# A change to a kernel

A Trainium2 kernel in raw Bass. Each change is traced through the code before it is run; then its result is given, and at the end why.

## The inputs

From the reference program:

~~~python
kernel_name = 'mk_adaln_d1_jaxref_r8_610ca8'
~~~

The reference program's inputs, by name, type and shape:

~~~text
L0_attn_hidden_states: float32 [1, 1024, 512]
L0_attn_scales_q: float32 [4, 4096]
L0_attn_scales_k: float32 [4, 1024]
L0_attn_scales_v: float32 [4, 1024]
L0_attn_scales_o: float32 [32, 512]
L0_attn_qw_q: int32 [512, 4096]
L0_attn_qw_k: int32 [512, 1024]
L0_attn_qw_v: int32 [512, 1024]
L0_attn_qw_o: int32 [4096, 512]
L0_ffn_W_gate: float16 [1792, 512]
L0_ffn_W_up: float16 [1792, 512]
L0_ffn_W_down: float16 [512, 1792]
L0_c: float32 [1, 512]
L0_wmod: float32 [512, 3072]
~~~

## The kernel

This version passes the check below. Parts that the changes do not touch are left out, as marked.

~~~python
from contextlib import ExitStack
from concourse import mybir
ALU = mybir.AluOpType
ACT = mybir.ActivationFunctionType
AX = mybir.AxisListType
F32 = mybir.dt.float32
F32R = mybir.dt.float32r
BF16 = mybir.dt.bfloat16
F16 = mybir.dt.float16
I32 = mybir.dt.int32
P = 128
S, H = 1024, 512
NH, NKV, HD = 32, 8, 128
HPG = NH // NKV
M = 1792
KT = H // P
ST = S // P
QB = 512
NB = S // QB
TPB = QB // P
UNITS = NB * HPG
TILES = UNITS * TPB
# ... lines 23 to 27 left out
MT = M // P
# ... lines 29 to 31 left out
class Allocator:
    def __init__(self, nc, ctx):
        self.nc, self.ctx = nc, ctx
    def sbuf(self, name, shape, dt=F32):
        return self.ctx.enter_context(self.nc.sbuf_tensor(name, shape, dt))
    def sbuf_shared(self, name, shape, shared_shape=None):
        with self.nc.sbuf_tensor(name + "_place", shared_shape or shape, F32) as place:
            pass
        return self.sbuf(name, shape, F32R), place
    def psum(self, name, shape, dt=F32):
        return self.ctx.enter_context(self.nc.psum_tensor(name, shape, dt))
    def sem(self, name):
        return self.ctx.enter_context(self.nc.semaphore(name))
NU, NT = NKV * UNITS, NKV * TILES
AHEAD_Q = 3
# ... lines 47 to 59 left out
def all_outs():
    outs = []
    for n in range(NT):
        g, at = n // TILES, (n // TPB % UNITS, n % TPB)
        if g and at in OUT_EARLY:
            outs.append((n, TPB + OUT_EARLY.index(at)))
        if at in OUT_LATE:
            outs.append((n, OUT_LATE.index(at)))
    return outs
OUTS = all_outs()
# ... lines 70 to 74 left out
TURNS = {use: k for k, use in enumerate(all_turns())}
# ... lines 76 to 85 left out
def jobs_at(g, u):
    return [(g + LATER[kind], kind, h) for kind, h in JOBS_AT.get(u, ()) if g + LATER[kind] < NKV]
# ... lines 88 to 107 left out
for _job in JOBS_LIST:
    if _job[1] == "O":
        FULL_RANK[_job] = len(FULL_RANK)
    else:
# ... lines 112 to 118 stand in the diff
    ctx = ExitStack()
    with ctx:
        al = Allocator(nc, ctx)
        sbuf, psum, sem = al.sbuf, al.psum, al.sem
        cosT, sinT = sbuf("cosT", [P, S]), sbuf("sinT", [P, S])
        v_hi, v_lo = sbuf("v_hi", [P, ST, HD], F32R), sbuf("v_lo", [P, ST, HD], F32R)
# ... lines 125 to 127 left out
        wo_hi = [sbuf(f"wo_hi{h}", [P, H], F32R) for h in range(HPG)]
        wo_lo = [sbuf(f"wo_lo{h}", [P, H], F32R) for h in range(HPG)]
        w_int, w_scale = sbuf("w_int", [P, 2, H], I32), sbuf("w_scale", [P, H])
        w_full = sbuf("w_full", [P, H])
        s_cols = sbuf("s_cols", [P, KT, NKV * JOBS])
        qT_hi, qT_lo = sbuf("qT_hi", [P, 2, QB], F32R), sbuf("qT_lo", [P, 2, QB], F32R)
        q_raw = sbuf("q_raw", [P, 2, QB])
        k_sined, roped = sbuf("k_sined", [P, QB]), sbuf("roped", [P, QB])
        cosed, sined = gates[:, 0, :], gates[:, 1, :]
        probs = sbuf("probs", [P, 2, S])
        k_raw, v_raw = sbuf("k_raw", [P, NB, QB]), sbuf("v_raw", [P, NB, QB])
        (ctx_hi, w_shift), (ctx_lo, w_scale1) = (al.sbuf_shared(n, [P, HPG, QB]) for n in ("ctx_hi", "ctx_lo"))
        ctx_full = sbuf("ctx_full", [P, 2, QB])
        r_spread = z2
# ... lines 142 to 147 stand in the diff
        TURN, CTX, PROJ = [ps[:, 4, :], ps[:, 5, :]], ps[:, 6, :], ps[:, 7, :]
        KV_BANK = [ps[:, 1, :], ps[:, 3, :]]
        START_BANK = [ps[:, 0, :], ps[:, 1, :], ps[:, 2, :], ps[:, 6, :]]
        xn, s_rows = acc, k_sined
        mod1_rows = probs[:, 1, :].rearrange("p (a n) -> p a n", n=H)
        ln_stats, ln_mv, ln_var, ln_std, ln_rstd, ln_fix = columns
# ... lines 154 to 162 left out
        LAST_OUT = [TURN[0], TURN[1], PROJ, CTX]
        c_loaded, consts_loaded, tables_loaded = sem("c_loaded"), sem("consts_loaded"), sem("tables_loaded")
        shift_loaded, scale_loaded, s_rows_loaded = sem("shift_loaded"), sem("scale_loaded"), sem("s_rows_loaded")
        x_loaded = [sem(f"x_loaded{b}") for b in range(NB)]
        silu_done, ones_ready, s_turned, s_copied = (
            sem(n) for n in ("silu_done", "ones_ready", "s_turned", "s_copied"))
        shift_sums, scale_sums, mod1_ready, mod1_copied = (
            sem(n) for n in ("shift_sums", "scale_sums", "mod1_ready", "mod1_copied"))
        n1_stats, n1_aggr, n1_var, n1_std, n1_rstd, n1_xn, n1_turned = (
            sem("n1_" + n) for n in ("stats", "aggr", "var", "std", "rstd", "xn", "turned"))
        n1_z, n1_hi, n1_lo_even, n1_lo_odd = (sem("n1_" + n) for n in ("z", "hi", "lo_even", "lo_odd"))
        pT_zeroed, acc_zeroed = sem("pT_zeroed"), sem("acc_zeroed")
        w_loaded = [sem("w_loaded0"), sem("w_loaded1")]
        w_scale_loaded = sem("w_scale_loaded")
        w_cast, w_dequant, w_hi_done, w_lo_done = (sem(n) for n in ("w_cast", "w_dequant", "w_hi_done", "w_lo_done"))
        kv_quarter, kv_first, kv_sums = sem("kv_quarter"), sem("kv_first"), sem("kv_sums")
        k_swapped, q_swapped = sem("k_swapped"), sem("q_swapped")
        k_cos, k_sin, k_roped, k_hi_done, k_lo_done = (
            sem(n) for n in ("k_cos", "k_sin", "k_roped", "k_hi_done", "k_lo_done"))
        v_turned, v_hi_done, v_lo_done = sem("v_turned"), sem("v_hi_done"), sem("v_lo_done")
        q_quarter, q_first, q_sums = sem("q_quarter"), sem("q_first"), sem("q_sums")
        q_cos, q_sin, q_roped, q_hi_done, q_lo_done = (
            sem(n) for n in ("q_cos", "q_sin", "q_roped", "q_hi_done", "q_lo_done"))
# ... lines 186 to 191 stand in the diff
        mod2_loaded = [sem(f"mod2_loaded{kt}") for kt in range(KT)]
        mod2_sums, mod2_rows, mod2_steps = sem("mod2_sums"), sem("mod2_rows"), sem("mod2_steps")
        x_first_loaded, gates_copied = sem("x_first_loaded"), sem("gates_copied")
        residual_scaled, residual_added = sem("residual_scaled"), sem("residual_added")
        n2_stats, n2_aggr, n2_var, n2_std, n2_rstd, n2_xn, n2_turned = (
            sem("n2_" + n) for n in ("stats", "aggr", "var", "std", "rstd", "xn", "turned"))
        n2_z, n2_hi, n2_lo_even, n2_lo_odd = (sem("n2_" + n) for n in ("z", "hi", "lo_even", "lo_odd"))
# ... lines 199 to 217 left out
        def turned_parts(n, j0, nj):
            at, t = j0 + TPB * (1 - n // (HPG * TPB) % 2), n % TPB
# ... lines 220 to 230 left out
            return KV_BANK[1] if n % TILES < TILES // 2 and n // TILES + 1 < NKV else PROJ
        def pv_parts(n):
            unit, t = n // TPB - 1, n % TPB
            if unit < 0:
# ... lines 235 to 241 stand in the diff
            else:
                eng.wait_ge(q_sums, w * (KT - 1) + kt)
        def wait_kv_part(eng, g, item, kt):
            number = g * 2 * NB + item
# ... lines 246 to 265 left out
        def outs_upto(n):
            return sum(1 for k, _ in OUTS if k <= n)
        def split_slots(n):
            g, u, t, unit = place(n)
            at = {(3, 2): 0, (3, 3): 1, (4, 1): 2, (5, 1): 3, (7, 2): 4, (7, 3): 5}.get((u, t))
            if at is not None:
                return [g * UNITS + at]
            if g and (u, t) == (0, 1):
                return [g * UNITS - 2]
            if g and (u, t) == (1, 1):
                return [g * UNITS - 1]
            return []
# ... lines 278 to 288 left out
        def _(sp):
            def load_job(number):
# ... lines 291 to 294 left out
                sp.dma_start(w_int[:, slot, :], wjobs[g, JOB_ROW[kind] + h]).then_inc(w_loaded[slot], 16)
                if kind == "O":
                    if FULL_RANK[JOBS_LIST[number]]:
                        sp.wait_ge(w_dequant, FULL_RANK[JOBS_LIST[number]])
                    sp.dma_start(w_scale[:, :], sjobs[g, JWO + h].partition_broadcast(P)).then_inc(w_scale_loaded, 16)
            def wait_used(number):
                job = JOBS_LIST[number]
                if job[1] == "O":
                    sp.wait_ge(w_dequant, FULL_RANK[job] + 1)
                else:
                    sp.wait_ge(w_cast, CAST_RANK[job] + 1)
            def swap_halves(out, src, done):
                sp.dma_start(out[0:64, :], src[64:128, :]).then_inc(done, 16)
                sp.dma_start(out[64:128, :], src[0:64, :]).then_inc(done, 16)
            def k_swap(g, half):
                i = g * NB + half
                sp.wait_ge(kv_sums, (g * 2 * NB + half + 1) * (KT - 1))
                if i:
                    sp.wait_ge(k_roped, i)
                swap_halves(k_sined, k_raw[:, half, :], k_swapped)
            def q_swap(w):
                sp.wait_ge(q_sums, (w + 1) * (KT - 1))
                if w:
                    sp.wait_ge(q_roped, w)
                swap_halves(sined, q_raw[:, w % 2, :], q_swapped)
            def load_x(b, loaded):
                sp.dma_start(x[:, b * TPB:(b + 1) * TPB, :],
                             x_dram[b * QB:(b + 1) * QB, :].rearrange("(t p) n -> p t n", p=P)).then_inc(loaded[b], 16)
            def load_mod2(j, kt):
                col = MOD2[j][0]
                sp.dma_start(mod2_places[kt], wmod_dram[kt * P:(kt + 1) * P, col * H:(col + 1) * H])\
                    .then_inc(mod2_loaded[kt], 16)
            sp.dma_start(c_col[:, :], c_dram).then_inc(c_loaded, 16)
            for j, (w, loaded) in enumerate(((w_shift, shift_loaded), (w_scale1, scale_loaded))):
                sp.dma_start(w[:, :, :], wmod_dram[:, j * H:(j + 1) * H].rearrange("(t p) n -> p t n", p=P))\
                    .then_inc(loaded, 16)
            load_x(0, x_loaded)
            sp.dma_start(ident[:, :], ident_dram).then_inc(consts_loaded, 16)
            sp.dma_start(masks[:, :, :], masks_dram).then_inc(consts_loaded, 16)
            sp.dma_start(s_rows[0:NKV * JOBS, :], sjobs.rearrange("g k n -> (g k) n")).then_inc(s_rows_loaded, 16)
# ... lines 335 to 337 left out
            sp.dma_start(cosT[:, :], cos_dram).then_inc(tables_loaded, 16)
            sp.dma_start(sinT[:, :], sin_dram).then_inc(tables_loaded, 16)
# ... lines 340 to 348 left out
            q_swap(1)
            load_job(8)
            load_job(9)
            for n in range(NT):
# ... lines 353 to 360 stand in the diff
                            sp.wait_ge(mod2_sums, (j - 1) * KT + kt + 1)
                        elif kt == 0:
                            sp.wait_ge(scores_ready, TILES * (NKV - 1))
                        load_mod2(j, kt)
                for number in LOAD_AT.get(n, ()):
                    load_job(number)
                if n == NT - 2 * TPB:
                    sp.wait_ge(mod2_steps, 13)
                    sp.wait_ge(q_quarter, NU * KT)
                    for i in range(TPB):
                        sp.dma_start(x_first[i][:, :], x_dram[i * P:(i + 1) * P, :]).then_inc(x_first_loaded, 16)
            sp.wait_ge(side_done, 2 * NU)
            load_x(1, x_again)
            for s in range(2):
                sp.dma_start(raw[:, s, :], ffn_dram[s]).then_inc(raw_loaded[s], 16)
        @block.gpsimd
        def _(pool):
# ... lines 378 to 398 left out
            def k_sin_part(g, half):
                i = g * NB + half
                pool.wait_ge(k_swapped, 32 * (i + 1))
                pool.tensor_tensor(k_sined[:, :], k_sined[:, :], sinT[:, half_columns(half)], ALU.mult).then_inc(k_sin, 1)
# ... lines 403 to 407 left out
            def q_sin_part(w):
                pool.wait_ge(q_swapped, 32 * (w + 1))
                pool.tensor_tensor(sined, sined, sinT[:, q_columns(w)], ALU.mult).then_inc(q_sin, 1)
# ... lines 411 to 413 left out
                if w:
                    pool.wait_ge(q_lo_done, w)
                pool.tensor_tensor(roped[:, :], cosed, sined, ALU.add).then_inc(q_roped, 1)
            def q_lo_part(w):
# ... lines 418 to 423 stand in the diff
                                   ALU.subtract).then_inc(ctx_lo_done, 1)
            def residual(i):
                pool.wait_ge(out_added, len(OUTS) - TPB + i + 1)
                pool.tensor_tensor(acc[:, i, :], acc[:, i, :], gate_a, ALU.mult).then_inc(residual_scaled, 1)
# ... lines 428 to 452 left out
            q_sin_part(1)
            q_add(1)
            pool.memset(acc[:, :, :], 0.0).then_inc(acc_zeroed, 1)
            cast(JOBS_LIST[6])
# ... lines 457 to 472 stand in the diff
                elif job:
                    cast(job)
                if g == NKV - 1:
                    if (u, t) == (7, 0):
# ... lines 477 to 480 left out
                    if (u, t) == (7, 2):
                        residual(2)
                    if (u, t) == (7, 3):
                        residual(3)
# ... lines 485 to 490 stand in the diff
        @block.scalar
        def _(act):
            def wo_hi_part(job):
                g, _, h = job
                act.wait_ge(w_dequant, FULL_RANK[job] + 1)
                if g:
                    act.wait_ge(out_ready, outs_upto(g * TILES + 3 * TPB + 1))
                act.copy(wo_hi[h][:, :], w_full[:, :]).then_inc(w_hi_done, 1)
# ... lines 499 to 509 left out
            def q_hi(w):
                act.wait_ge(q_roped, w + 1)
                act.copy(qT_hi[:, w % 2, :], roped[:, :]).then_inc(q_hi_done, 1)
            def k_hi(g, half):
                act.wait_ge(k_roped, g * NB + half + 1)
                act.copy(kT_hi[:, half_of_keys(g, half)], k_raw[:, half, :]).then_inc(k_hi_done, 1)
            def v_hi_part(g, half):
                act.wait_ge(v_turned, g * NB + half + 1)
                act.copy(v_hi[:, half * TPB:(half + 1) * TPB, :].rearrange("p t d -> p (t d)"),
                         KV_BANK[1]).then_inc(v_hi_done, 1)
            def turn(n):
                unit, t = n // TPB, n % TPB
                if unit:
                    act.wait_ge(side_done, 2 * unit - 1 + t // 2)
                for c, (j0, nj) in enumerate(chunks_of(n)):
                    act.wait_ge(turn_ready, CHUNKS_UPTO[n] + c + 1)
                    act.copy(turned_parts(n, j0, nj)[0], chunk_view(n, c, nj)).then_inc(turn_hi, 1)
            def exponential(n):
                unit, t = n // TPB, n % TPB
# ... lines 529 to 538 stand in the diff
                if unit % HPG == 0 and unit:
                    g, u = unit // UNITS, unit % UNITS
                    act.wait_ge(out_ready, outs_upto(g * TILES + (u + 3) * TPB + 2))
                act.copy(ctx_hi[:, unit % HPG, :], ctx_full[:, unit % 2, :]).then_inc(ctx_hi_done, 1)
            def root(b):
# ... lines 544 to 546 left out
            def first_piece_hi(n):
                kt, c = piece_at(n)
                act.wait_ge(n1_z, n + 1)
                act.copy(hT_hi[:, kt, c], START_Z[n % KT]).then_inc(n1_hi, 1)
# ... lines 551 to 555 left out
            for kt in range(KT):
                turned = START_BANK[3][:, kt * rows:(kt + 1) * rows].rearrange("p (g k) -> p g k", k=JOBS)
                columns_out = s_cols[:, kt, :].rearrange("p (g k) -> p g k", k=JOBS)
                act.copy(columns_out[:, :, 0:JWQ], turned[:, :, 0:JWQ])
# ... lines 560 to 579 left out
            kv_first_part(0, 3, START_BANK[0])
            k_hi(0, 1)
            for n in range(NT):
                g, u, t, unit = place(n)
                if n >= 2:
# ... lines 585 to 592 stand in the diff
                        kv_first_part((n - 1) // TILES + 1, q // KT, KV_BANK[0])
                if t == 0 and unit + 1 < NU:
                    q_hi(unit + 1)
                if t == 1 and unit + AHEAD_Q < NU:
                    q_first_part(unit + AHEAD_Q, PROJ)
                if (u, t) == (3, 1) and g + 1 < NKV:
                    k_hi(g + 1, 0)
                if (u, t) == (0, 1) and g:
# ... lines 601 to 606 stand in the diff
            turn(NT - 2)
            ctx_hi_part(NU - 2)
            act.wait_ge(n2_var, 1)
            act.activation(ln_std[:, 0:TPB], ln_var[:, 0:TPB], ACT.Sqrt).then_inc(n2_std, 1)
            turn(NT - 1)
            r_copy(NU - 1)
            ctx_hi_part(NU - 1)
            for n in range(KT):
                act.wait_ge(n2_z, n + 1)
                act.copy(hT_hi[:, n, 0:QB], PIECE_Z[n]).then_inc(n2_hi, 1)
        @block.vector
        def _(dve):
            def dequant(job):
# ... lines 620 to 625 left out
                dve.scalar_tensor_tensor(out=w_full[:, :], in0=w_int[:, slot, :], scalar=-ZERO,
                                         in1=w_scale[:, :], op0=ALU.add, op1=ALU.mult).then_inc(w_dequant, 1)
            def q_sum(w, kt, bank):
                dve.wait_ge(q_quarter, w * KT + kt + 1)
                wait_q_part(dve, w, kt - 1)
                dve.scalar_tensor_tensor(out=q_raw[:, w % 2, :], in0=bank, scalar=q_scale(w, kt), in1=q_raw[:, w % 2, :],
                                         op0=ALU.mult, op1=ALU.add).then_inc(q_sums, 1)
            def kv_sum(g, item, kt, bank):
                dve.wait_ge(kv_quarter, (g * 2 * NB + item) * KT + kt + 1)
                wait_kv_part(dve, g, item, kt - 1)
                dve.scalar_tensor_tensor(out=kv_raw(item), in0=bank, scalar=kv_scale(g, item, kt), in1=kv_raw(item),
                                         op0=ALU.mult, op1=ALU.add).then_inc(kv_sums, 1)
            def q_cos_part(w):
                dve.wait_ge(q_sums, (w + 1) * (KT - 1))
                if w:
                    dve.wait_ge(q_roped, w)
                dve.tensor_tensor(cosed, q_raw[:, w % 2, :], cosT[:, q_columns(w)], ALU.mult).then_inc(q_cos, 1)
            def k_cos_part(g, half):
                dve.wait_ge(k_swapped, 32 * (g * NB + half + 1))
                dve.tensor_tensor(k_raw[:, half, :], k_raw[:, half, :], cosT[:, half_columns(half)],
                                  ALU.mult).then_inc(k_cos, 1)
# ... lines 647 to 656 left out
            def turn(n):
                for c, (j0, nj) in enumerate(chunks_of(n)):
                    hi, lo = turned_parts(n, j0, nj)
                    dve.wait_ge(turn_hi, CHUNKS_UPTO[n] + c + 1)
                    dve.tensor_tensor(lo, chunk_view(n, c, nj), f32(hi), ALU.subtract).then_inc(turn_lo, 1)
            def minimum(n):
                dve.wait_ge(scores_ready, n + 1)
                view = scores_view(n)
                dve.tensor_reduce(neg_max[:, n % 2:n % 2 + 1], view, AX.XY if len(view.shape) == 3 else AX.X,
# ... lines 666 to 679 stand in the diff
                if number == 0:
                    dve.wait_ge(acc_zeroed, 1)
                dve.tensor_tensor(acc[:, tile, :], src, acc[:, tile, :], ALU.add).then_inc(out_added, 1)
            def weigh(rows, kt, total, sums, count):
                if kt == 0:
                    dve.tensor_scalar(total, rows, c_silu[:, kt:kt + 1], None, ALU.mult).then_inc(sums, 1)
                else:
                    dve.wait_ge(sums, count)
                    dve.scalar_tensor_tensor(out=total, in0=rows, scalar=c_silu[:, kt:kt + 1], in1=total,
                                             op0=ALU.mult, op1=ALU.add).then_inc(sums, 1)
# ... lines 690 to 694 left out
            def gate_parts(j):
# ... lines 696 to 700 left out
                dve.tensor_scalar(work_a[:, :], rows, 0.0, 2.0, ALU.is_ge, ALU.mult).then_inc(mod2_steps, 1)
                dve.tensor_scalar(work_b[:, :], rows, -1.0, None, ALU.mult).then_inc(mod2_steps, 1)
            def gate_value(j):
# ... lines 704 to 708 left out
                dve.scalar_tensor_tensor(out=(gate_a, gate_b)[j], in0=work_a[:, :], scalar=-1.0, in1=work_b[:, :],
                                         op0=ALU.add, op1=ALU.mult).then_inc(mod2_steps, 1)
            def column_parts():
                every = ident[:, :].unsqueeze(1).to_broadcast([P, KT, P])
                for j, work in enumerate((work_a, work_b)):
# ... lines 714 to 716 left out
                    dve.tensor_tensor(work[:, :].rearrange("p (t n) -> p t n", n=P),
                                      MOD2_ROWS[j].rearrange("p (t n) -> p t n", n=P), every,
                                      ALU.mult).then_inc(mod2_steps, 1)
            def column_values():
                dve.wait_ge(mod2_steps, 10)
                dve.tensor_reduce(mod_cols[:, 2 * KT:3 * KT], work_a[:, :].rearrange("p (t n) -> p t n", n=P), AX.X,
# ... lines 723 to 726 left out
                dve.tensor_scalar(mod_cols[:, 3 * KT:4 * KT], mod_sum[:, :], 1.0, None, ALU.add).then_inc(mod2_steps, 1)
# ... lines 728 to 730 left out
            def mod2_work(u, t):
                if u < 2:
                    mod2_sum(u, t)
                elif u == 2:
                    for kt in {1: (0, 1), 2: (2,), 3: (3,)}.get(t, ()):
                        mod2_sum(2, kt)
                elif u == 3 and t < 2:
# ... lines 738 to 741 left out
                elif (u, t) == (3, 1):
                    gate_value(0)
                    gate_parts(1)
                elif (u, t) == (3, 2):
                    gate_value(1)
                elif (u, t) == (3, 3):
                    column_parts()
                elif (u, t) == (4, 0):
                    column_values()
                elif (u, t) == (7, 2):
                    second_stats(0)
                    second_stats(1)
                elif (u, t) == (7, 3):
                    second_stats(2)
            def tokens_first():
# ... lines 757 to 761 left out
                dve.tensor_tensor(fix, rstd, rstd, ALU.mult).then_inc(n2_rstd, 1)
                dve.wait_ge(n2_rstd, 2)
                dve.tensor_tensor(fix, fix, var, ALU.mult).then_inc(n2_rstd, 1)
                dve.wait_ge(n2_rstd, 3)
                dve.tensor_scalar(fix, fix, -0.5, 1.5, ALU.mult, ALU.add).then_inc(n2_rstd, 1)
                dve.wait_ge(n2_rstd, 4)
                dve.tensor_tensor(rstd, rstd, fix, ALU.mult).then_inc(n2_rstd, 1)
                dve.wait_ge(n2_rstd, 5)
                for i in range(TPB):
                    dve.tensor_scalar(xn_first[i], acc[:, i, :], ln_mv[:, i, 0:1], ln_rstd[:, i:i + 1],
                                      ALU.subtract, ALU.mult).then_inc(n2_xn, 1)
            def piece_z(n):
                dve.wait_ge(n2_turned, n + 1)
                dve.tensor_scalar(PIECE_Z[n], ps[:, n, :], mod_cols[:, 3 * KT + n:3 * KT + n + 1],
                                  mod_cols[:, 2 * KT + n:2 * KT + n + 1], ALU.mult, ALU.add).then_inc(n2_z, 1)
# ... lines 777 to 786 left out
            def tokens(b):
# ... lines 788 to 792 left out
                dve.tensor_tensor(fix, rstd, rstd, ALU.mult).then_inc(n1_rstd, 1)
                dve.wait_ge(n1_rstd, step + 2)
                dve.tensor_tensor(fix, fix, var, ALU.mult).then_inc(n1_rstd, 1)
                dve.wait_ge(n1_rstd, step + 3)
                dve.tensor_scalar(fix, fix, -0.5, 1.5, ALU.mult, ALU.add).then_inc(n1_rstd, 1)
                dve.wait_ge(n1_rstd, step + 4)
                dve.tensor_tensor(rstd, rstd, fix, ALU.mult).then_inc(n1_rstd, 1)
                dve.wait_ge(n1_rstd, step + 5)
                for i in range(b * TPB, (b + 1) * TPB):
                    dve.tensor_scalar(xn[:, i, :], x[:, i, :], ln_mv[:, i, 0:1], ln_rstd[:, i:i + 1],
                                      ALU.subtract, ALU.mult).then_inc(n1_xn, 1)
            def first_piece_z(n):
# ... lines 805 to 811 left out
                dve.tensor_scalar(START_Z[kt], PIECES[kt], mod1[:, KT + kt:KT + kt + 1], mod1[:, kt:kt + 1],
                                  ALU.mult, ALU.add).then_inc(n1_z, 1)
# ... lines 814 to 858 left out
            outs = {n: (number, tile) for number, (n, tile) in enumerate(OUTS)}
            for n in range(NT):
                g, u, t, unit = place(n)
                minimum(n)
                w, kt = (n - 1) // TPB + AHEAD_Q, (n - 1) % TPB
                summed = n and kt and w < NU
                late_out = n - 1 in outs and out_bank(n - 1) is PROJ
# ... lines 866 to 873 left out
                for q in kv_quarters(n - 1) if n else []:
                    if q % KT:
                        kv_sum((n - 1) // TILES + 1, q // KT, q % KT, KV_BANK[q % 2])
                if n - 1 in outs:
# ... lines 878 to 885 stand in the diff
                    k_cos_part(g + 1, u - 1)
                if (u, t) == (3, 2) and g + 1 < NKV:
                    k_lo_part(g + 1, 0)
                if (u, t) == (0, 2) and g:
# ... lines 890 to 895 left out
            recip(NU - 1)
# ... lines 897 to 905 left out
            ctx_scale(NU - 1)
            piece_z(0)
            dve.wait_ge(ctx_hi_done, NU)
            dve.wait_ge(ctx_lo_done, NU - 1)
            dve.tensor_tensor(ctx_lo[:, HPG - 1, :], ctx_full[:, 1, :], f32(ctx_hi[:, HPG - 1, :]),
                              ALU.subtract).then_inc(ctx_lo_done, 1)
# ... lines 912 to 916 left out
            for i in range(TPB):
                out_add(len(OUTS) + i, TPB + i, LAST_OUT[i])
        @block.tensor
        def _(pe):
# ... lines 921 to 924 left out
            def scores(n):
# ... lines 926 to 940 left out
                for k, (c0, c1) in enumerate(chunks):
# ... lines 942 to 948 left out
            def turn(n):
                pe.wait_ge(probs_ready, n + 1)
                for c, (j0, nj) in enumerate(chunks_of(n)):
                    wait_turn_bank(pe, n, c)
                    bank = turn_bank(n, c)
                    for j in range(nj):
                        mm = pe.transpose(bank[:, j * P:(j + 1) * P], probs[:, n % 2, (j0 + j) * P:(j0 + j + 1) * P],
# ... lines 956 to 969 stand in the diff
                mm.then_inc(r_turned, 1)
            def turn_values(g, half):
                item = g * 2 * NB + NB + half
                pe.wait_ge(kv_sums, (item + 1) * (KT - 1))
                if g + 1 < NKV:
                    wait_kv_part(pe, g + 1, half, 3 - 2 * half)
                elif half:
# ... lines 977 to 979 left out
                mm.then_inc(v_turned, 1)
            def times_v(unit, side, j0, j1):
                g, b = unit // UNITS, unit % UNITS // HPG
                pe.wait_ge(turn_lo, CHUNKS_UPTO[unit * TPB + 2 * side + 2])
# ... lines 984 to 990 stand in the diff
                    at = j + TPB * (1 - b)
                    pe.matmul(CTX[:, c], v_hi[:, j, :], pT_hi[:, at, c], start=(j == 0), stop=False)
                    pe.matmul(CTX[:, c], v_hi[:, j, :], pT_lo[:, at, c], start=False, stop=False)
                    mm = pe.matmul(CTX[:, c], v_lo[:, j, :], pT_hi[:, at, c], start=False, stop=(j == tiles - 1))
                if j1 == tiles:
                    mm.then_inc(side_done, 1)
            def kv_quarter_part(g, q):
# ... lines 998 to 1000 left out
                elif q in (5, 7):
                    pe.wait_ge(v_lo_done, (g - 1) * NB + (q - 3) // 2)
                elif q in (9, 11, 13, 15) and g > 1:
                    pe.wait_ge(out_added, outs_upto((g - 1) * TILES + q - 2))
                else:
                    wait_kv_part(pe, g, (q - 2) // KT, (q - 2) % KT)
                wait_weight(pe, (g, "KV"[item // NB], 0))
                quarter(KV_BANK[q % 2], (wk, wv)[item // NB], item % NB, kt, kv_quarter)
            def q_quarter_part(n):
# ... lines 1010 to 1017 stand in the diff
                    wait_q_part(pe, (n - 1) // TPB + AHEAD_Q, (n - 1) % TPB)
                wait_weight(pe, (w // UNITS, "Q", w % HPG))
                quarter(PROJ, wq[w % HPG], w % UNITS // HPG, t, q_quarter)
            def project_out(i, out):
# ... lines 1022 to 1067 left out
            for k, (kind, number) in enumerate(start):
# ... lines 1069 to 1087 left out
            outs = dict(OUTS)
# ... lines 1089 to 1091 left out
            for n in range(NT):
                g, u, t, unit = place(n)
                if n + 1 < NT:
                    scores(n + 1)
                w = unit + AHEAD_Q
                late_out = n in outs and out_bank(n) is PROJ
                if w < NU and late_out:
# ... lines 1099 to 1107 stand in the diff
                for q in kv_quarters(n):
                    kv_quarter_part(g + 1, q)
                if (u, t) in ((0, 3), (1, 1)):
                    turn_values(g, u)
                if n in outs:
                    if not late_out:
                        wait_kv_part(pe, g + 1, n % TILES // KT, n % TILES % KT)
                    elif w < NU:
                        wait_q_part(pe, w, t)
# ... lines 1117 to 1123 stand in the diff
                            wait_weight(pe, (g, "O", HPG - 1))
                    project_out(outs[n], out_bank(n))
                if g == NKV - 1 and (u, t) in ((2, 2), (3, 2)):
                    for j in range(2):
# ... lines 1128 to 1130 left out
                        pe.matmul(MOD2_ROWS[j], ones[:, 0:1].to_broadcast([P, P]), MOD2[2 * (u - 2) + j][1],
                                  start=True, stop=True).then_inc(mod2_rows, 1)
            turn(NT - 1)
            turn_recips(NU - 1)
            times_v(NU - 1, 0, 0, 6)
            times_v(NU - 1, 1, 0, 8)
            pe.wait_ge(n2_xn, TPB)
            for n in range(KT):
                for i in range(TPB):
# ... lines 1140 to 1146 stand in the diff
                project_out(TPB + i, LAST_OUT[i])
STEPS = NB * MT
TURN_AFTER = (9, 10)
def slot_uses():
# ... lines 1151 to 1157 left out
def ffn_phase(nc, hT_hi, hT_lo, x, x_in, xn, z, columns, mod_cols, gates, ident, raw, loaded, x_again, ffn_dram, out_dram):
    ctx = ExitStack()
    with ctx:
        al = Allocator(nc, ctx)
        sbuf, psum, sem = al.sbuf, al.psum, (lambda n: al.sem("ffn_" + n))
        w_gu = [sbuf(f"ffn_w_gu{s}", [P, 2 * KT, P], F32R) for s in range(2)]
        w_down = [sbuf(f"ffn_w_down{s}", [P, H], F32R) for s in range(2)]
        gated, mid = sbuf("ffn_gated", [P, 2, QB]), sbuf("ffn_mid", [P, 2, QB])
        mid_hi = [sbuf(f"ffn_mid_hi{s}", [P, QB], F32R) for s in range(2)]
        mid_lo = [sbuf(f"ffn_mid_lo{s}", [P, QB], F32R) for s in range(2)]
        fin = sbuf("ffn_fin", [P, TPB, H])
        ps = psum("ffn_ps", [P, 8, 512])
        gu_cast, down_cast, gate_up, silued, product, hi_done, lo_done, down = (
            sem(n) for n in ("gu_cast", "down_cast", "gate_up", "silued", "product", "hi_done", "lo_done", "down"))
        scaled, pool_added, dve_added, stored = sem("scaled"), sem("pool_added"), sem("dve_added"), sem("stored")
        last_down = sem("last_down")
        residual_scaled, residual_added = sem("residual_scaled"), sem("residual_added")
        n2_stats, n2_aggr, n2_var, n2_std, n2_rstd, n2_xn, n2_turned, n2_z, n2_hi, n2_lo = (
            sem("n2_" + n) for n in ("stats", "aggr", "var", "std", "rstd", "xn", "turned", "z", "hi", "lo"))
        ln_stats, ln_mv, ln_var, ln_std, ln_rstd, ln_fix = columns
        half, tiles, cols = slice(TPB, ST), range(TPB, ST), slice(QB, S)
# ... lines 1179 to 1186 left out
        def _(sp):
            for m in range(2, STEPS):
                sp.wait_ge(down_cast, m - 1)
                sp.dma_start(raw[:, m % 2, :], ffn_dram[m % MT]).then_inc(loaded[m % 2], 16)
            for i in range(ST):
                if i in DVE_ADDS:
                    sp.wait_ge(dve_added, DVE_ADDS.index(i) + 1)
                else:
                    sp.wait_ge(pool_added, i + 1)
                sp.dma_start(out_dram[i * P:(i + 1) * P, :], x[:, i, :]).then_inc(stored, 16)
            sp.wait_ge(stored, 16 * ST)
        @block.gpsimd
        def _(pool):
            for k, i in enumerate(tiles):
                pool.tensor_tensor(x[:, i, :], x[:, i, :], gates[:, 0, :], ALU.mult).then_inc(residual_scaled, 1)
                pool.wait_ge(residual_scaled, k + 1)
                if k == 0:
                    pool.wait_ge(x_again[1], 16)
# ... lines 1205 to 1214 left out
        def _(act):
            for m in range(STEPS):
# ... lines 1217 to 1220 left out
                act.copy(mid_hi[s][:, :], mid[:, s, :]).then_inc(hi_done, 1)
# ... lines 1222 to 1224 left out
                if m in TURN_AFTER:
                    for k in range(2):
# ... lines 1227 to 1230 left out
                        act.activation(z[:, n % 2, :], piece(n), ACT.Identity, bias=mod_cols[:, 2 * KT + n:2 * KT + n + 1],
                                       scale=mod_cols[:, 3 * KT + n:3 * KT + n + 1]).then_inc(n2_z, 1)
                        act.wait_ge(n2_z, n + 1)
                        act.copy(hT_hi[:, n, cols], z[:, n % 2, :]).then_inc(n2_hi, 1)
        @block.vector
        def _(dve):
            def cast_gu(m):
                dve.wait_ge(loaded[m % 2], (m // 2 + 1) * 16)
                dve.tensor_copy(w_gu[m % 2][:, :, :].rearrange("p a n -> p (a n)"),
                                raw[:, m % 2, 0:2 * H]).then_inc(gu_cast, 1)
            def cast_down(m):
                dve.tensor_copy(w_down[m % 2][:, :], raw[:, m % 2, 2 * H:3 * H]).then_inc(down_cast, 1)
            def second_norm(m):
# ... lines 1244 to 1247 left out
                if m == TPB + 1:
                    for k, i in enumerate(tiles):
# ... lines 1250 to 1253 left out
                if m == 7:
# ... lines 1255 to 1258 left out
                    dve.tensor_tensor(fix, rstd, rstd, ALU.mult).then_inc(n2_rstd, 1)
                    dve.wait_ge(n2_rstd, 2)
                    dve.tensor_tensor(fix, fix, var, ALU.mult).then_inc(n2_rstd, 1)
                    dve.wait_ge(n2_rstd, 3)
                    dve.tensor_scalar(fix, fix, -0.5, 1.5, ALU.mult, ALU.add).then_inc(n2_rstd, 1)
                    dve.wait_ge(n2_rstd, 4)
                    dve.tensor_tensor(rstd, rstd, fix, ALU.mult).then_inc(n2_rstd, 1)
                if m in (7, 8):
                    dve.wait_ge(n2_rstd, 5)
                    for i in (TPB + 2 * (m - 7), TPB + 2 * (m - 7) + 1):
                        dve.tensor_scalar(xn[:, i, :], x[:, i, :], ln_mv[:, i, 0:1], ln_rstd[:, i:i + 1],
                                          ALU.subtract, ALU.mult).then_inc(n2_xn, 1)
# ... lines 1271 to 1273 left out
            for m in range(STEPS):
                b, s, slot = m // MT, m % 2, slot_of("step", m)
                dve.wait_ge(silued, m + 1)
                dve.tensor_tensor(mid[:, s, :], gated[:, s, :], ps[:, 2 * slot + 1, :], ALU.mult).then_inc(product, 1)
# ... lines 1278 to 1287 left out
                if m == MT - 1:
                    dve.wait_ge(down, MT)
                    for t in range(TPB):
                        dve.tensor_tensor(fin[:, t, :], ps[:, 4 + t, :], gates[:, 1, :], ALU.mult).then_inc(scaled, 1)
            dve.wait_ge(pool_added, TPB)
            for t in range(TPB):
                dve.wait_ge(last_down, t + 1)
                dve.tensor_tensor(fin[:, t, :], ps[:, 4 + t, :], gates[:, 1, :], ALU.mult).then_inc(scaled, 1)
# ... lines 1296 to 1299 left out
        def _(pe):
# ... lines 1301 to 1322 left out
            def project_down(m):
                s, first, last = m % 2, m % MT == 0, m % MT == MT - 1
# ... lines 1325 to 1327 left out
                for t in range(TPB):
                    q = slice(t * P, (t + 1) * P)
                    pe.matmul(ps[:, 4 + t, :], mid_hi[s][:, q], w_down[s][:, :], start=first, stop=False)
# ... lines 1331 to 1335 left out
            def turn(p):
# ... lines 1337 to 1339 left out
                for n in (2 * p, 2 * p + 1):
                    for k, i in enumerate(tiles):
# ... lines 1342 to 1353 left out
def build(nc, x, wmod, c, wjobs, sjobs, ffn, cos, sin, ident_dram, masks_dram, r_scratch, out):
    ctx = ExitStack()
    with ctx:
        al = Allocator(nc, ctx)
        hT_hi, hT_lo = al.sbuf("hT_hi", [P, KT, S], F32R), al.sbuf("hT_lo", [P, KT, S], F32R)
        acc = al.sbuf("acc", [P, ST, H])
        ident = al.sbuf("ident", [P, P])
        masks = al.sbuf("masks", [P, 2, P], BF16)
        mod_cols = al.sbuf("mod_cols", [P, 4 * KT])
        gates, z2 = al.sbuf("gates", [P, 2, H]), al.sbuf("z2", [P, 2, QB])
        (pT_hi, x_place), (pT_lo, xn2) = al.sbuf_shared("pT_hi", [P, ST, QB]), al.sbuf_shared("pT_lo", [P, ST, QB])
        with nc.sbuf_tensor("raw", [P, 2, 3 * H], F16) as raw:
            pass
        kT_parts = [al.sbuf_shared(n, [P, 3 * QB]) for n in ("kT_hi", "kT_lo")]
        columns = [al.sbuf("ln_" + n, [P, ST, k] if k else [P, ST])
                   for n, k in (("stats", 6), ("mv", 2), ("var", 0), ("std", 0), ("rstd", 0), ("fix", 0))]
# ... lines 1370 to 1376 stand in the diff
           L0_attn_qw_q, L0_attn_qw_k, L0_attn_qw_v, L0_attn_qw_o, L0_ffn_W_gate, L0_ffn_W_up, L0_ffn_W_down,
           L0_c, L0_wmod):
    import numpy as np
    import concourse.bacc as bacc
# ... lines 1381 to 1390 left out
    wjobs = jobs(by_head(array(L0_attn_qw_k), NKV), by_head(array(L0_attn_qw_v), NKV),
                 by_head(array(L0_attn_qw_q), NH), array(L0_attn_qw_o).reshape(NH, HD, H))
    sjobs = jobs(scale_by_head(array(L0_attn_scales_k), NKV), scale_by_head(array(L0_attn_scales_v), NKV),
# ... lines 1394 to 1396 left out
    ffn = np.ascontiguousarray(np.concatenate(
# ... lines 1398 to 1401 left out
    cos = np.ascontiguousarray(np.concatenate([np.cos(angle), np.cos(angle)], axis=1).T.astype(np.float32))
    sin = np.ascontiguousarray(np.concatenate([-np.sin(angle), np.sin(angle)], axis=1).T.astype(np.float32))
# ... lines 1404 to 1407 left out
    arrays = {"x": array(L0_attn_hidden_states)[0], "wmod": array(L0_wmod),
              "c": np.ascontiguousarray(array(L0_c).reshape(KT, P).T), "wjobs": wjobs, "sjobs": sjobs,
              "ffn": ffn, "cos": cos, "sin": sin, "ident": np.eye(P, dtype=np.float32), "masks": masks}
# ... lines 1411 to 1413 left out
    r_scratch = nc.dram_tensor("r_scratch", (2, QB), F32, kind="Internal").ap()
    out = nc.dram_tensor("out", (S, H), F32, kind="ExternalOutput").ap()
    build(nc, aps["x"], aps["wmod"], aps["c"], aps["wjobs"], aps["sjobs"], aps["ffn"], aps["cos"], aps["sin"],
          aps["ident"], aps["masks"], r_scratch, out)
    r = run_bass_kernel_spmd(nc, [{"in_" + n: a for n, a in arrays.items()}], core_ids=[0])
    return r.results[0]["out"].reshape(1, S, H)
~~~

## The check

Each version is built for the chip and then run in the instruction-level simulator with its race detector on. The run must end, and the outputs must be finite and agree with the reference within bounds. A version can fail by a data race, a semaphore race, a deadlock, NaN or inf, wrong values, a read of memory that it has not written, or a refusal by the build. The simulator fills memory that was never written with NaN and refuses most reads of bytes that still belong to an earlier tile. The race detector takes semaphore waits and drains, with what follows from them, as order. Queue order serves between TensorE's matmuls and transposes, except in the row-tile case below; on another engine it does not order a compute instruction's write after an earlier compute instruction's read, whatever the distance. It also counts as data races, when nothing orders them, two engines on one PSUM bank and 32-partition quadrant, reads included; two matmuls from different row tiles of one tiling mode into one bank and quadrant; and two Pool instructions in which different Q7 cores both read or both write the same 16 partitions, the cores being counted from each operand's start partition. A wait on an engine's compute instruction covers its earlier compute instructions. Most reads of SBUF or PSUM bytes last written under another tensor's name are refused, padding included.

## Change 1, to the kernel above

~~~diff
--- before.py
+++ after.py
@@ -112,7 +112,7 @@
         CAST_RANK[_job] = len(CAST_RANK)
 JOB_ROW = {"K": JWK, "V": JWV, "Q": JWQ, "O": JWO}
 def attention_phase(nc, hT_hi, hT_lo, acc, ident, masks, kT_parts, pT_hi, pT_lo, x, z2, gates, mod_cols, raw,
-                    columns, x_again, raw_loaded, ffn_dram, x_dram, wmod_dram, c_dram,
+                    columns, x_again, raw_loaded, r_scratch, ffn_dram, x_dram, wmod_dram, c_dram,
                     wjobs, sjobs, cos_dram, sin_dram, ident_dram, masks_dram):
     (kT_hi, kT_hi_place), (kT_lo, kT_lo_place) = kT_parts
     identb, maskb = masks[:, 0, :], masks[:, 1, :]
@@ -142,6 +142,7 @@
         neg_max = sbuf("neg_max", [P, 2])
         mod_sum = sbuf("mod_sum", [P, KT])
         row_sum, row_recip = sbuf("row_sum", [P, 2, TPB]), sbuf("row_recip", [P, 2, TPB])
+        recip_blocks = sbuf("recip_blocks", [P, TPB, 32])
         c_col, c_silu, ones = sbuf("c_col", [P, KT]), sbuf("c_silu", [P, KT]), sbuf("ones", [P, 1])
         mod1 = sbuf("mod1", [P, 2 * KT])
         ps = psum("ps", [P, 8, 512])
@@ -186,6 +187,8 @@
         scores_ready, min_ready, probs_ready = sem("scores_ready"), sem("min_ready"), sem("probs_ready")
         turn_ready, turn_hi, turn_lo = sem("turn_ready"), sem("turn_hi"), sem("turn_lo")
         recip_ready, r_turned, r_copied = sem("recip_ready"), sem("r_turned"), sem("r_copied")
+        blocks_turned, r_stored, r_loaded, ctx_copied = (
+            sem(n) for n in ("blocks_turned", "r_stored", "r_loaded", "ctx_copied"))
         side_done, ctx_scaled, ctx_hi_done, ctx_lo_done = (
             sem(n) for n in ("side_done", "ctx_scaled", "ctx_hi_done", "ctx_lo_done"))
         out_ready, out_added = sem("out_ready"), sem("out_added")
@@ -235,7 +238,7 @@
                 return []
             half = TPB if unit % UNITS >= HPG else 2
             first = 0 if unit % UNITS else 1
-            return {first: [(0, 0, 2 * half - 2)], 2: [(1, 0, half), (1, half, 2 * half)]}.get(t, [])
+            return {first: [(0, 0, 2 * half - 2)], 2: [(1, 0, 2 * half)]}.get(t, [])
         def wait_q_part(eng, w, kt):
             if kt == 0:
                 eng.wait_ge(q_first, w + 1)
@@ -353,8 +356,18 @@
                 g, u, t, unit = place(n)
                 if t == 0 and u in (1, 2) and g + 1 < NKV:
                     k_swap(g + 1, u - 1)
+                if t == 1 and unit:
+                    sp.wait_ge(blocks_turned, unit)
+                    sp.dma_start(r_scratch[(unit - 1) % 2].rearrange("(t a q) -> a t q", t=TPB, q=32),
+                                 recip_blocks[0:P:32, :, :]).then_inc(r_stored, 16)
                 if t == 1 and unit + 2 < NU:
                     q_swap(unit + 2)
+                if t == 2 and unit:
+                    sp.wait_ge(r_stored, 16 * unit)
+                    if unit >= 3:
+                        sp.wait_ge(ctx_scaled, unit - 2)
+                    sp.dma_start(r_spread[:, (unit - 1) % 2, :], r_scratch[(unit - 1) % 2].partition_broadcast(P))\
+                        .then_inc(r_loaded, 16)
                 if g == NKV - 1:
                     for j, kt in MOD2_LOADS.get(n % TILES, ()):
                         if j:
@@ -418,6 +431,11 @@
                 pool.wait_ge(q_hi_done, w + 1)
                 pool.tensor_tensor(qT_lo[:, w % 2, :], roped[:, :], f32(qT_hi[:, w % 2, :]),
                                    ALU.subtract).then_inc(q_lo_done, 1)
+            def ctx_scale(unit):
+                pool.wait_ge(ctx_copied, unit + 1)
+                pool.wait_ge(r_loaded, 16 * (unit + 1))
+                pool.tensor_tensor(ctx_full[:, unit % 2, :], ctx_full[:, unit % 2, :], r_spread[:, unit % 2, :],
+                                   ALU.mult).then_inc(ctx_scaled, 1)
             def ctx_lo_part(unit):
                 pool.wait_ge(ctx_hi_done, unit + 1)
                 pool.tensor_tensor(ctx_lo[:, unit % HPG, :], ctx_full[:, unit % 2, :], f32(ctx_hi[:, unit % HPG, :]),
@@ -457,16 +475,22 @@
             cast(JOBS_LIST[7])
             for n in range(NT):
                 g, u, t, unit = place(n)
+                if t == 0 and unit >= 2:
+                    ctx_scale(unit - 2)
                 if t == 1 and unit + 1 < NU:
                     q_lo_part(unit + 1)
+                if t == 2:
+                    for w in split_slots(n):
+                        ctx_lo_part(w)
                 if t == 2 and unit + 2 < NU:
                     q_sin_part(unit + 2)
                     q_add(unit + 2)
                 if t == 1 and u in (1, 2) and g + 1 < NKV:
                     k_sin_part(g + 1, u - 1)
                     k_add(g + 1, u - 1)
-                for w in split_slots(n):
-                    ctx_lo_part(w)
+                if t != 2:
+                    for w in split_slots(n):
+                        ctx_lo_part(w)
                 job = job_at(n)
                 if job and job[1] == "O":
                     wo_lo_part(job)
@@ -485,6 +509,7 @@
                         pool.wait_ge(q_roped, NU)
                         for j, gate in enumerate((gate_a, gate_b)):
                             pool.tensor_copy(gates[:, j, :], gate).then_inc(gates_copied, 1)
+            ctx_scale(NU - 2)
             ctx_lo_part(NU - 2)
             piece_lo(pool, 0, n2_lo_even)
             piece_lo(pool, 2, n2_lo_even)
@@ -529,10 +554,14 @@
                 act.wait_ge(min_ready, n + 1)
                 act.activation(probs_view(n), scores_view(n), ACT.Exp, bias=neg_max[:, n % 2:n % 2 + 1], scale=-1.0,
                                accum_out=row_sum[:, unit % 2, t:t + 1]).then_inc(probs_ready, 1)
+            def ctx_copy(unit):
+                act.wait_ge(side_done, 2 * (unit + 1))
+                if unit >= 2:
+                    act.wait_ge(ctx_lo_done, unit - 1)
+                act.copy(ctx_full[:, unit % 2, :], CTX).then_inc(ctx_copied, 1)
             def r_copy(unit):
-                act.wait_ge(r_turned, unit + 1)
-                if unit >= 2:
-                    act.wait_ge(ctx_scaled, unit - 1)
+                act.wait_ge(r_turned, 1)
+                act.wait_ge(ctx_scaled, unit - 1)
                 act.copy(r_spread[:, unit % 2, :], PROJ).then_inc(r_copied, 1)
             def ctx_hi_part(unit):
                 act.wait_ge(ctx_scaled, unit + 1)
@@ -585,8 +614,6 @@
                     turn(n - 2)
                 if (u, t) in ((1, 0), (1, 2)):
                     v_hi_part(g, t // 2)
-                if t == 3 and unit:
-                    r_copy(unit - 1)
                 exponential(n)
                 for q in kv_quarters(n - 1) if n else []:
                     if q % KT == 0:
@@ -601,6 +628,8 @@
                     k_hi(g, 1)
                 for w in split_slots(n):
                     ctx_hi_part(w)
+                if t == 3 and unit:
+                    ctx_copy(unit - 1)
                 job = job_at(n)
                 if job and job[1] == "O":
                     wo_hi_part(job)
@@ -666,14 +695,17 @@
                                   ALU.min).then_inc(min_ready, 1)
             def recip(unit):
                 dve.wait_ge(probs_ready, (unit + 1) * TPB)
-                if unit >= 2:
-                    dve.wait_ge(r_turned, unit - 1)
                 dve.reciprocal(row_recip[:, unit % 2, :], row_sum[:, unit % 2, :]).then_inc(recip_ready, 1)
+            def recip_turn(unit):
+                if unit:
+                    dve.wait_ge(r_stored, 16 * unit)
+                dve.wait_ge(recip_ready, unit + 1)
+                dve.transpose(recip_blocks[:, :, :].rearrange("p t q -> p (t q)"),
+                              row_recip[:, unit % 2, :].unsqueeze(2).to_broadcast([P, TPB, 32])).then_inc(blocks_turned, 1)
             def ctx_scale(unit):
                 dve.wait_ge(side_done, 2 * (unit + 1))
-                dve.wait_ge(r_copied, unit + 1)
-                if unit >= 2:
-                    dve.wait_ge(ctx_lo_done, unit - 1)
+                dve.wait_ge(r_copied, 1)
+                dve.wait_ge(ctx_lo_done, unit - 1)
                 dve.tensor_tensor(ctx_full[:, unit % 2, :], CTX, r_spread[:, unit % 2, :], ALU.mult).then_inc(ctx_scaled, 1)
             def out_add(number, tile, src):
                 dve.wait_ge(out_ready, number + 1)
@@ -878,8 +910,7 @@
                     out_add(*outs[n - 1], out_bank(n - 1))
                 if t == 0 and unit:
                     recip(unit - 1)
-                if t == 3 and unit:
-                    ctx_scale(unit - 1)
+                    recip_turn(unit - 1)
                 if t == 1 and unit + 2 < NU:
                     q_cos_part(unit + 2)
                 if t == 1 and u in (1, 2) and g + 1 < NKV:
@@ -956,14 +987,9 @@
                                           ident[:, :])
                     mm.then_inc(turn_ready, 1)
             def turn_recips(unit):
-                n, w = (unit + 1) * TPB + 2, unit + 1 + AHEAD_Q
                 pe.wait_ge(recip_ready, unit + 1)
-                if w < NU and n - 1 not in outs:
-                    wait_q_part(pe, w, 1)
-                else:
-                    pe.wait_ge(out_added, outs_upto(n - 1))
-                    pe.wait_ge(q_sums, min(NU * (KT - 1), w * (KT - 1) + 1))
-                    pe.wait_ge(r_copied, unit)
+                pe.wait_ge(out_added, len(OUTS))
+                pe.wait_ge(q_sums, NU * (KT - 1))
                 for t in range(TPB):
                     mm = pe.transpose(PROJ[:, t * P:(t + 1) * P], row_recip[:, unit % 2, t:t + 1].to_broadcast([P, P]),
                                       ident[:, :])
@@ -984,7 +1010,7 @@
                 if unit % HPG == 0:
                     pe.wait_ge(v_lo_done, g * NB + b + 1)
                 if side == 0 and j0 == 0 and unit:
-                    pe.wait_ge(ctx_scaled, unit)
+                    pe.wait_ge(ctx_copied, unit)
                 c = slice(side * 2 * P, (side + 1) * 2 * P)
                 tiles = b * TPB + 2 * side + 2
                 for j in range(j0, j1):
@@ -1010,8 +1036,6 @@
                 w, t = n // TPB + AHEAD_Q, n % TPB
                 if n == 0:
                     pe.wait_ge(n1_z, NB * KT)
-                elif t == 2 and n > TPB:
-                    pe.wait_ge(r_copied, n // TPB)
                 elif n - 1 in outs and out_bank(n - 1) is PROJ:
                     pe.wait_ge(out_added, outs_upto(n - 1))
                 else:
@@ -1099,9 +1123,7 @@
                     q_quarter_part(n)
                 if n:
                     turn(n - 1)
-                for k, (side, j0, j1) in enumerate(pv_parts(n)):
-                    if k:
-                        turn_recips(unit - 1)
+                for side, j0, j1 in pv_parts(n):
                     times_v(unit - 1, side, j0, j1)
                 if w < NU and not late_out:
                     q_quarter_part(n)
@@ -1117,7 +1139,6 @@
                     else:
                         pe.wait_ge(q_sums, NU * (KT - 1))
                         pe.wait_ge(out_added, outs_upto(n - 1))
-                        pe.wait_ge(r_copied, unit if t > 2 else unit - 1)
                     if outs[n] % TPB == 0:
                         pe.wait_ge(ctx_lo_done, unit // HPG * HPG)
                         if outs[n] == 0:
@@ -1140,7 +1161,7 @@
                     mm = pe.transpose(ps[:, n, i * P:(i + 1) * P], xn_first[i][:, n * P:(n + 1) * P], ident[:, :])
                 mm.then_inc(n2_turned, 1)
             pe.wait_ge(turn_lo, CHUNKS_UPTO[NT])
-            pe.wait_ge(r_copied, NU)
+            pe.wait_ge(r_copied, 1)
             pe.wait_ge(out_added, len(OUTS))
             pe.wait_ge(ctx_lo_done, NU)
             for i in range(TPB):
@@ -1370,7 +1391,7 @@
         x_again = [al.sem(f"x_again{b}") for b in range(NB)]
         raw_loaded = [al.sem("raw_loaded0"), al.sem("raw_loaded1")]
         attention_phase(nc, hT_hi, hT_lo, acc, ident, masks, kT_parts, pT_hi, pT_lo, x_place, z2, gates,
-                        mod_cols, raw, columns, x_again, raw_loaded, ffn, x, wmod, c, wjobs, sjobs, cos, sin, ident_dram, masks_dram)
+                        mod_cols, raw, columns, x_again, raw_loaded, r_scratch, ffn, x, wmod, c, wjobs, sjobs, cos, sin, ident_dram, masks_dram)
         ffn_phase(nc, hT_hi, hT_lo, acc, x_place, xn2, z2, columns, mod_cols, gates, ident, raw, raw_loaded, x_again, ffn,
                   out)
 def kernel(L0_attn_hidden_states, L0_attn_scales_q, L0_attn_scales_k, L0_attn_scales_v, L0_attn_scales_o,
~~~

### Trace

1. The hunks in order.
- Signature, and call in `build`: pass `r_scratch`, a DRAM tensor (2, 512).
- New SBUF `recip_blocks` [128, 4, 32] F32, 512 bytes per partition.
- New semaphores `blocks_turned, r_stored, r_loaded, ctx_copied`.
- `pv_parts`: the t=2 work becomes one part.
- SP: at t=1 a store of `recip_blocks` to `r_scratch`, at t=2 a broadcast load into `r_spread`.
- Pool: new `ctx_scale`, called at t=0 and once after the loop; `ctx_lo_part` moves earlier at t=2.
- ACT: new `ctx_copy` from CTX at t=3; `r_copy` is only for the last unit.
- DVE: `recip` loses its `r_turned` wait; new `recip_turn`; `ctx_scale` is only for the last unit.
- PE: `turn_recips` only at the end; `r_copied` waits leave `q_quarter_part` and the out path; `times_v` waits on `ctx_copied`.

2. Values of the new path. The DVE transpose works on 32×32 blocks. Its input is `row_recip[p, t]` repeated 32 times, so output row 32a, block t, column q holds the reciprocal of partition 32a+q. Rows `0:P:32` give a = 0..3, stored at t·128 + a·32 + q, which is the query order of the 512 columns. The broadcast load then puts the same row on every partition. Values and shapes agree. Operands are SBUF and 4 bytes wide. The Trainium skill does not say whether a zero-step input is accepted by the block transpose; nothing printed speaks against it.

3. Does `recip(k)` overwrite `row_recip[k%2]` while `recip_turn(k-2)` still reads it? The old wait is gone. Before `recip(k)`, DVE has run `recip_turn(k-1)`, which waits `r_stored, 16 * (k-1)`. Store k-2 is in that count, and it was issued after `blocks_turned` k-1, the end of `recip_turn(k-2)`. The order holds; for k=2 the wait is 16. The same line keeps `recip_blocks` from being rewritten before its store ends, and only one store is in flight at a time, so `r_stored` is unambiguous.

4. `ctx_full` and CTX. `ctx_copy(m)` waits `side_done` 2(m+1) and `ctx_lo_done` m-1, so `ctx_lo_part(m-2)` has finished, and that one waited for the high part. PE waits `ctx_copied, unit` before reusing CTX. Pool's `ctx_scale` waits `ctx_copied`. These close.

5. Slots for a possible cycle. Pool (7,0) runs `ctx_scale(5)`; (7,2) runs `ctx_lo_part(4)`; ACT (7,3) runs `ctx_hi_part(5)` and then `ctx_copy(6)`, which needs `ctx_lo_done` 5. That count comes from Pool (7,2). At (3,3), `ctx_copy(2)` needs 1, from Pool (3,2). SP's load k waits `ctx_scaled` k-1, from Pool at unit k, t=0. No cycle appears.

6. Now `r_loaded`. All loads increment one semaphore: `.then_inc(r_loaded, 16)`. The reader is `pool.wait_ge(r_loaded, 16 * (unit + 1))`. Load k is issued at unit k+1, t=2, after `sp.wait_ge(r_stored, 16 * unit)` and, from unit 3, `sp.wait_ge(ctx_scaled, unit - 2)`, that is k-1. Count k-1 means `ctx_scale(0..k-2)` are done, so load k-2 has landed. It says nothing of load k-1.

7. First trips. Load 0 is issued at unit 1, t=2. Load 1 is issued at unit 2, t=2, where `unit >= 3` is false, so the only new wait is `r_stored` 32. Pool's `ctx_scale(0)`, at unit 2, t=0, waits `r_loaded` 16. Can load 1 be in flight while load 0 is unfinished or that wait is still pending? A chain from `ctx_scale(0)` to SP's load 1 is needed.

8. Chain through the store: store 1 needs `blocks_turned` 2, hence `recip(1)`, hence `probs_ready` 8. ACT's `ctx_copy(0)` comes at (1,3) after `exponential(7)`, so even the input of `ctx_scale(0)` may come after `probs_ready` 8. DVE also passes `minimum(8)`; its scores use `qT_lo` of unit 2, made on Pool at unit 1, t=1, before `ctx_scale(0)`. No order there.

9. Chain through `q_swap`: at unit 2, t=1, `q_swap(4)` waits `q_roped` 4, the add of w=3, on Pool at unit 1, t=2. That is again before `ctx_scale(0)`. Its `q_sums` wait is met by DVE and PE. `k_swap(1, 1)` at unit 2, t=0 waits `k_roped` 3, the add at Pool unit 1, t=1. None covers `r_loaded` 16.

10. A middle trip, k=20: load 20 is issued at unit 21, t=2 after `ctx_scaled` 19, so `ctx_scale(18)` and load 18 are done. `q_swap(23)` waits for the add of w=22, on Pool at unit 20, t=2, after `ctx_scale(18)`. `ctx_scale(19)`, with wait 320, stands at Pool unit 21, t=0. ACT's high part waits of unit 21 come too late to gate the store. By these waits alone, loads 19 and 20 may overlap.

11. Could job loads on SP close it? Lines 291 to 294 and `LOAD_AT` are left out. `wait_used` on a non-O job rests on Pool's `w_cast`, but an O job's rests on DVE. With six cast jobs to eight units per group, the `w_cast` waits alone cannot order every pair of loads.

12. Consequence: the DMA page of the Trainium skill states that 16 engines post their increments independently, that DMAs from one issuing engine are not completed first in, first out, and that two DMAs in flight on one semaphore can fill each other's count. So `r_loaded` 16k can be met partly by load k's increments while load k-1 lacks some. The wait is ambiguous.

13. `r_scratch` reuse: store k overwrites the half read by load k-2; the score chain through Pool unit k leads back to `ctx_scale(k-2)` and its `r_loaded` wait (the PE wait on `qT_lo` is in left-out lines). This order is only as good as that wait.

14. The tail. Pool's `ctx_scale(NU-2)` and DVE's `ctx_scale(NU-1)` both increment `ctx_scaled`. ACT's `ctx_hi_part(NU-2)` waits `ctx_scaled` NU-1 before `r_copy(NU-1)`, and DVE waits `r_copied` 1. They are ordered. In `turn_recips`, `out_added` and `q_sums` guard PROJ.

15. Weighing: values, buffers and tail close. The one open fault is `r_loaded`, shared by two loads that nothing orders, reached as soon as units 1 and 2. The forecast is a semaphore race on `r_loaded`; the doubt is whether a left-out wait orders the first pairs.

Verdict before the run: it fails with a semaphore race (chance of passing: 20 in 100).

### Result

The version failed with a semaphore race.

~~~text
SemaphoreRace: SP (I-121) increments semaphore 172:r_loaded from 16 to 32 and is not ordered after Pool (I-1035)'s wait for it >= 16, which can be met by SP (I-109) (incremented it to 16) and also by this update: on hardware the wait may pass after either.
~~~

## Trying a fix

Steps 6 and 7 found it: semaphore 172 is `r_loaded`; SP I-109 is load 0, SP I-121 load 1, and Pool I-1035 holds the wait for 16 of `ctx_scale(0)`. A repair must keep neighbouring loads from sharing a count; one semaphore per half of `r_spread` does.

~~~diff
--- before.py
+++ after.py
@@ -188,6 +188,6 @@
         turn_ready, turn_hi, turn_lo = sem("turn_ready"), sem("turn_hi"), sem("turn_lo")
         recip_ready, r_turned, r_copied = sem("recip_ready"), sem("r_turned"), sem("r_copied")
-        blocks_turned, r_stored, r_loaded, ctx_copied = (
-            sem(n) for n in ("blocks_turned", "r_stored", "r_loaded", "ctx_copied"))
+        blocks_turned, r_stored, ctx_copied = (sem(n) for n in ("blocks_turned", "r_stored", "ctx_copied"))
+        r_loaded = [sem(f"r_loaded{s}") for s in range(2)]
         side_done, ctx_scaled, ctx_hi_done, ctx_lo_done = (
             sem(n) for n in ("side_done", "ctx_scaled", "ctx_hi_done", "ctx_lo_done"))
@@ -368,5 +368,5 @@
                         sp.wait_ge(ctx_scaled, unit - 2)
                     sp.dma_start(r_spread[:, (unit - 1) % 2, :], r_scratch[(unit - 1) % 2].partition_broadcast(P))\
-                        .then_inc(r_loaded, 16)
+                        .then_inc(r_loaded[(unit - 1) % 2], 16)
                 if g == NKV - 1:
                     for j, kt in MOD2_LOADS.get(n % TILES, ()):
@@ -434,5 +434,5 @@
             def ctx_scale(unit):
                 pool.wait_ge(ctx_copied, unit + 1)
-                pool.wait_ge(r_loaded, 16 * (unit + 1))
+                pool.wait_ge(r_loaded[unit % 2], 16 * (unit // 2 + 1))
                 pool.tensor_tensor(ctx_full[:, unit % 2, :], ctx_full[:, unit % 2, :], r_spread[:, unit % 2, :],
                                    ALU.mult).then_inc(ctx_scaled, 1)
~~~

Load k now shares its semaphore with load k-2 only, and the printed `ctx_scaled` wait puts load k after `ctx_scale(k-2)` and its wait. Counts run 16, 32 and so on per half. No wait is added, so no new cycle; one semaphore more should fit. The remaining doubt is a fault hidden by the first, chiefly the reuse of `r_scratch`, whose order likely rests on left-out PE waits for `qT_lo`. Chance of passing: 82 in 100.

The patched version passed the check.

The run confirms that the reported race is gone and that no second fault shows in the check; it was not on a chip. The patch cures the fault and gives up no overlap and no part of the change, at the price of one more semaphore. Two wordings of the try are false. "A repair must keep neighbouring loads from sharing a count" is too strict: an SP wait that puts each load after the completion of the load before it would also remove the race, with one semaphore. The other is "with load k-2 only". All loads of one parity share a semaphore, so k-4 does too; the `ctx_scaled` wait still orders them.

## Why change 1 failed

The deciding rule: an update that a wait does not count, but that could meet it, must be ordered after the wait or after the increments that the wait counts. The message reports that load 1 is not ordered after the wait. Only Pool's `ctx_scale` waits on `r_loaded`, and by the message no other wait orders load 1 after load 0's increments. Before the change, `r_spread` was filled by ACT's `r_copy`, and DVE waited for `r_copied`, raised by one engine's instructions in turn.

A chip could be harmed. The skill's DMA page reports stale partitions in one test program. Here `ctx_scale` could multiply by `r_spread` bytes that have not landed.

The trace in hindsight. Step 7 posed the deciding question, steps 8 and 9 found no chain from `ctx_scale(0)` to load 1, and step 12 gave the shared-count rule. Step 6 is false in "so load k-2 has landed": `ctx_scale(k-2)` waits for 16(k-1), and load k-1, issued after only `ctx_scaled` k-2, can supply part of that count. Step 10 repeats the error in "load 18 are done". Step 12 in effect corrects both. Step 11 rested on left-out lines (`LOAD_AT`, part of `load_job`); the message settles that they do not order the reported pair. Step 13's doubt about `r_scratch` depended on the same wait, which is sound in the patched version, and on the left-out PE wait for `qT_lo`; the printed lines do not show that wait, and only the passed check speaks for it. Step 2's open question, the zero-step transpose input, is settled for build and simulator by the patched version, which keeps it.

To carry over. When a change lets successive DMA loads share one completion semaphore, with a wait for each load's count in turn, check that each load is ordered after the consumer's wait for the load just before it, or after that load's completion, and not only after the consumer that frees its slot. Otherwise add such an order or give each slot its own semaphore.
